# A change to a kernel

A Trainium2 kernel in raw Bass. Each change is traced through the code before it is run; then its result is given, and at the end why.

## The kernel

This version passes the check below. Parts that the changes do not touch are left out, as marked.

~~~python
import concourse.bass as bass
from concourse import mybir
from contextlib import ExitStack
F32 = mybir.dt.float32
BF16 = mybir.dt.bfloat16
ALU = mybir.AluOpType
ACT = mybir.ActivationFunctionType
AX = mybir.AxisListType
P = 128
C = 256
CK = C // P
CH = 512
TT = CH // P
HEADS, KVH, HD = 16, 4, 16
REP = HEADS // KVH
KW = KVH * HD
NE = 8
DI, DS, DTR = 512, 16, 16
DM = DI // P
TAPS = 4
HALO = TAPS - 1
WIN = CH + 2 * HALO
UNITS = DM * DS
class Phase:
# ... lines 25 to 28 left out
    def sb(self, name, shape, dtype=F32):
        return self.ctx.enter_context(self.nc.sbuf_tensor(f"{self.tag}_{name}", shape, dtype))
    def sem(self, name):
        self.sems.append(self.nc.alloc_semaphore(f"{self.tag}_{name}"))
        return self.sems[-1]
    def __exit__(self, *exc):
        if exc[0] is None:
# ... lines 36 to 39 left out
def looped(eng, n, body):
    if n > 1:
        with eng.Fori(0, n - 1) as i:
            body(i, False)
    body(n - 1, True)
def hold(eng, sem, value, passed):
    eng.wait_ge(sem, value)
    eng.sem_inc(passed, 1)
def rows(ap, i):
    return ap[bass.ds(i * CH, CH), :].rearrange("(t p) c -> p t c", p=P)
def cols(ap, i):
    return ap[:, bass.ds(i * CH, CH)].rearrange("(m p) t -> p m t", p=P)
def make_constants(nc, ident):
    with Phase(nc, "const") as ph:
        made = ph.sem("made")
        with nc.Block() as block:
            @block.gpsimd
            def _(pool):
                nc.gpsimd.memset(ident[:, :], 0.0).then_inc(made, 1)
                pool.wait_ge(made, 1)
                nc.gpsimd.affine_select(out=ident[:, :], in_=ident[:, :], compare_op=ALU.not_equal, fill=1.0,
                                        base=0, pattern=[[-1, P]], channel_multiplier=1).then_inc(made, 1)
                pool.wait_ge(made, 2)
def ffn_in(nc, tag, psum, ident, x, t_out, qp, kp, v_out, w_norm, wqT, wkT, wvT, B, S):
    NC = S // CH
    n_chunks = B * NC
    STORES = 16 * (TT + 3 * (CK + 1))
    with Phase(nc, tag) as ph:
        sb, sem = ph.sb, ph.sem
# ... lines 69 to 88 left out
        dve_passed, sp_passed = sem("dve_passed"), sem("sp_passed")
# ... lines 90 to 92 left out
        stored = sem("stored")
        with nc.Block() as block:
            @block.sync
            def _(sp):
# ... lines 97 to 101 left out
                def chunk(i, last):
                    if not last:
# ... lines 104 to 108 left out
                    b, token = i // NC, bass.ds((i % NC) * CH, CH)
                    for t in range(TT):
                        sp.dma_start(v_out[bass.ds(b * KVH, KVH), bass.ds((i % NC) * CH + t * P, P), :]
                                     .rearrange("g p d -> p g d"),
                                     vs[:, t, :].rearrange("p (g d) -> p g d", g=KVH)).then_inc(stored, 16)
                    for part, done in enumerate((high, mid, low)):
                        sp.wait_ge(done, 2 * (i + 1))
                        for m in range(CK):
                            heads = bass.ds(b * HEADS + m * (P // HD), P // HD)
                            sp.dma_start(qp[heads, part, :, token], q3[:, part, m, :]).then_inc(stored, 16)
                        sp.dma_start(kp[bass.ds(b * KVH, KVH), part, :, token], k3[:, part, :]).then_inc(stored, 16)
                looped(sp, n_chunks, chunk)
                sp.wait_ge(t_stored, 16 * n_chunks)
                sp.wait_ge(stored, STORES * n_chunks)
            @block.vector
            def _(dve):
                def norm(i):
# ... lines 126 to 128 left out
                    hold(dve, stats, 2 * TT * i + TT, dve_passed)
# ... lines 130 to 151 left out
                def split(i):
                    dve.wait_ge(q_ps, i + 1)
                    dve.wait_ge(high, 2 * i + 1)
                    nc.vector.tensor_tensor(qr[:, :, :], psum[:, 2:4, :], q3[:, 0, :, :], ALU.subtract).then_inc(rest, 1)
                    dve.wait_ge(high, 2 * i + 2)
                    nc.vector.tensor_tensor(kr[:, :], psum[0:KW, 4, :], k3[:, 0, :], ALU.subtract).then_inc(rest, 1)
                    dve.wait_ge(stored, STORES * i)
                    dve.wait_ge(mid, 2 * i + 1)
                    nc.vector.tensor_tensor(q3[:, 2, :, :], qr[:, :, :], q3[:, 1, :, :], ALU.subtract).then_inc(low, 1)
                    dve.wait_ge(mid, 2 * i + 2)
                    nc.vector.tensor_tensor(k3[:, 2, :], kr[:, :], k3[:, 1, :], ALU.subtract).then_inc(low, 1)
                norm(0)
                def chunk(i, last):
                    if not last:
                        norm(i + 1)
                    split(i)
                looped(dve, n_chunks, chunk)
            @block.tensor
            def _(pe):
                pe.wait_ge(w_in, 64)
                def chunk(i, last):
                    pe.wait_ge(aT_sb, CK * i)
                    for t in range(TT):
                        pe.wait_ge(a_ready, TT * i + t + 1)
                        for k in range(CK):
                            ins = nc.tensor.transpose(psum[:, k, t * P:(t + 1) * P], an[:, t, k * P:(k + 1) * P],
                                                      ident[:, :])
                    ins.then_inc(aT_ps, 1)
# ... lines 180 to 182 left out
                    for m in range(CK):
                        for k in range(CK):
                            ins = nc.tensor.matmul(psum[:, 2 + m, :], wq[:, k, m * P:(m + 1) * P], aT[:, k, :],
                                                   start=k == 0, stop=k == CK - 1)
                    ins.then_inc(q_ps, 1)
                    for k in range(CK):
                        ins = nc.tensor.matmul(psum[0:KW, 4, :], wk[:, k, :], aT[:, k, :],
                                               start=k == 0, stop=k == CK - 1)
                    ins.then_inc(k_ps, 1)
                    for t in range(TT):
                        for k in range(CK):
                            ins = nc.tensor.matmul(psum[:, 5, t * KW:(t + 1) * KW], aT[:, k, t * P:(t + 1) * P],
                                                   wv[:, k, :], start=k == 0, stop=k == CK - 1)
                    ins.then_inc(v_ps, 1)
                looped(pe, n_chunks, chunk)
            @block.scalar
            def _(act):
# ... lines 200 to 204 left out
                def chunk(i, last):
# ... lines 206 to 209 left out
                    if not last:
                        root(i + 1)
                    act.wait_ge(q_ps, i + 1)
                    act.wait_ge(stored, STORES * i)
                    nc.scalar.activation(q3[:, 0, :, :], psum[:, 2:4, :], ACT.Copy).then_inc(high, 1)
                    act.wait_ge(k_ps, i + 1)
                    nc.scalar.activation(k3[:, 0, :], psum[0:KW, 4, :], ACT.Copy).then_inc(high, 1)
                    act.wait_ge(v_ps, i + 1)
                    nc.scalar.activation(vs[:, :, :], psum[:, 5, 0:TT * KW].rearrange("p (t n) -> p t n", n=KW),
                                         ACT.Copy).then_inc(v_ready, 1)
                    act.wait_ge(rest, 2 * i + 1)
                    nc.scalar.activation(q3[:, 1, :, :], qr[:, :, :], ACT.Copy).then_inc(mid, 1)
                    act.wait_ge(rest, 2 * i + 2)
                    nc.scalar.activation(k3[:, 1, :], kr[:, :], ACT.Copy).then_inc(mid, 1)
                root(0)
                looped(act, n_chunks, chunk)
PARTS = 6 * HD
SROWS = PARTS + 3
VW = 32
NEG = -3.0e38
def attention(nc, tag, psum, ident, qp, kp, v_in, ao, B, S):
    NT_Q = S // P
# ... lines 232 to 296 stand in the diff
                        src = qp[bass.ds(it * REP, REP), 0:n, :, :]
                        sp.dma_start(q[row:row + n * HD, :, :], src.rearrange("h p d t -> (p d) h t")).then_inc(loaded[par], 16)
                        for r in range(n):
                            sp.dma_start(k[row + r * HD:row + (r + 1) * HD, :],
                                         kp[bass.ds(it, 1), 3 - n, :, :].rearrange("o d t -> (o d) t")).then_inc(loaded[par], 16)
                        row += n * HD
                    sp.dma_start(v[:, :, 0:HD], v_in[bass.ds(it, 1), :, :].rearrange("o (n p) d -> p (o n) d", p=P)
                                 ).then_inc(loaded[par], 16)
                def put_maxima(it, par):
# ... lines 306 to 335 stand in the diff
                            hold(pool, e_ready, E0 + 2 * (it * NB + s + 1), pool_passed)
                            part = E[:, s % PB, :, off:off + P]
                            nc.gpsimd.affine_select(out=part, in_=part, compare_op=ALU.is_ge, fill=0.0, base=0,
                                                    pattern=[[0, REP], [1, P]], channel_multiplier=-1).then_inc(masked, 1)
                phase_steps(pool, step)
# ... lines 341 to 413 stand in the diff
                        off = max(diag(s), 0) * P
                        def score(h):
                            if h % 2 == 0:
                                pe.wait_ge(e_ready, E0 + 2 * (it * NB + s) + h // 2 - 1)
                            ins = nc.tensor.matmul(psum[:, h, off:CH], k[:, kb * P:(kb + 1) * P],
# ... lines 419 to 447 stand in the diff
                    act.wait_ge(mT_ps, it + 1)
                    act.wait_ge(m_in, 48 * it)
                    nc.scalar.activation(m3[:, 0, :], psum[0:MROWS, turn_bank(("max", 0)), 0:P], ACT.Copy).then_inc(m_high, 1)
                def split_middle(it):
                    act.wait_ge(m_rest, it + 1)
                    nc.scalar.activation(m3[:, 1, :], mr[:, :], ACT.Copy).then_inc(m_mid, 1)
# ... lines 454 to 460 stand in the diff
                            act.wait_ge(s_ps, 2 * (it * NB + s) + hp + 1)
                            if hp == 0:
# ... lines 463 to 503 stand in the diff
                    dve.wait_ge(m_mid, it + 1)
                    nc.vector.tensor_tensor(m3[:, 2, :], mr[:, :], m3[:, 1, :], ALU.subtract).then_inc(m_low, 1)
                def normalise(it, qb):
                    dve.wait_ge(oT_ps, it * NQB + qb + 1)
                    o = psum[:, turn_bank(("out", qb)), :].rearrange("p (t h d) -> p t h d", t=TT, h=REP)
                    dve.wait_ge(normed, it * NQB + qb)
                    nc.vector.reciprocal(rec[:, :, :], o[:, :, :, HD]).then_inc(recip, 1)
                    dve.wait_ge(recip, it * NQB + qb + 2)
                    dve.wait_ge(stored, 16 * (it * NQB + qb))
                    nc.vector.tensor_tensor(on[:, :, :, :], o[:, :, :, 0:HD],
                                            rec[:, :, :].unsqueeze(3).to_broadcast([P, TT, REP, HD]), ALU.mult
                                            ).then_inc(normed, 1)
                dve.wait_ge(recip, 1)
                for s in range(NB):
# ... lines 518 to 535 stand in the diff
    ADDED0 = 6
    with Phase(nc, tag) as ph:
        sb, sem = ph.sb, ph.sem
        aos = sb("aos", [P, TT, C])
        ts = sb("ts", [P, TT, C])
        xs = [sb(f"xs{p}", [P, TT, C]) for p in range(2)]
        h = [sb(f"h{p}", [P, TT, C]) for p in range(2)]
        un = sb("un", [P, TT, C])
        aT = sb("aT", [P, CK, CH])
        uT = [sb(f"uT{p}", [P, CK, CH]) for p in range(2)]
        acc = sb("acc", [P, 2, C])
        res = sb("res", [P, TT, C])
        sq = sb("sq", [P, C])
        ss, va, ri, rs = (sb(n, [P, TT]) for n in ("ss", "va", "ri", "rs"))
        lg, ex, sel = (sb(n, [P, TT, NE]) for n in ("lg", "ex", "sel"))
        comb = [sb(f"comb{p}", [P, TT, NE]) for p in range(2)]
        gt, ge, gl, gu, above = (sb(n, [P, TT, NE, NE]) for n in ("gt", "ge", "gl", "gu", "above"))
# ... lines 553 to 560 left out
        w_in, ones, masks, sp_passed = sem("w_in"), sem("ones"), sem("masks"), sem("sp_passed")
# ... lines 562 to 566 left out
        e_ps, added, r_ready, stored = sem("e_ps"), sem("added"), sem("r_ready"), sem("stored")
        BANK_A, BANK_O, BANK_L, BANKS_E = 0, 2, 2, (4, 5, 6, 7)
        def phase_steps(eng, step):
            if n_chunks > 2:
                with eng.Fori(0, n_chunks // 2 - 1) as j:
# ... lines 572 to 575 left out
        with nc.Block() as block:
            @block.sync
            def _(sp):
                def load(i, par, first=False):
                    if not first:
                        hold(sp, aT_ps, i, sp_passed)
                        hold(sp, h_ready, 2 * i, sp_passed)
                    sp.dma_start(aos[:, :, :], rows(ao, i)).then_inc(at_in, 16)
                    sp.dma_start(ts[:, :, :], rows(t_in, i)).then_inc(at_in, 16)
                    if not first:
                        sp.wait_ge(r_ready, TT * (i - 1))
                    sp.dma_start(xs[par][:, :, :], rows(x, i)).then_inc(x_in[par], 16)
                load(0, 0, True)
# ... lines 589 to 593 left out
                def step(i, par, nxt):
                    if nxt:
                        load(i + 1, 1 - par)
                    sp.wait_ge(r_ready, TT * (i + 1))
                    sp.dma_start(rows(x_out, i), res[:, :, :]).then_inc(stored, 16)
                phase_steps(sp, step)
                sp.wait_ge(stored, 16 * n_chunks)
            @block.gpsimd
            def _(pool):
# ... lines 603 to 608 left out
            def _(pe):
                pe.wait_ge(w_in, 80)
                def project(i):
                    pe.wait_ge(at_in, 32 * (i + 1))
                    pe.wait_ge(uT_sb, CK * i)
                    for t in range(TT):
                        for k in range(CK):
                            ins = nc.tensor.transpose(psum[:, BANK_A + k, t * P:(t + 1) * P],
                                                      aos[:, t, k * P:(k + 1) * P], ident[:, :])
                    ins.then_inc(aT_ps, 1)
                    pe.wait_ge(aT_sb, CK * (i + 1))
                    pe.wait_ge(l_sb, i)
                    for t in range(TT):
                        o = psum[:, BANK_O + t // 2, (t % 2) * C:(t % 2 + 1) * C]
                        for k in range(CK):
                            ins = nc.tensor.matmul(o, aT[:, k, t * P:(t + 1) * P], wo[:, k, :],
                                                   start=k == 0, stop=k == CK - 1)
                        if t % 2:
                            ins.then_inc(o_ps, 1)
                def gate(i, par):
                    for t in range(TT):
                        pe.wait_ge(u_ready, TT * i + t + 1)
                        for k in range(CK):
                            ins = nc.tensor.transpose(psum[:, BANK_A + k, t * P:(t + 1) * P],
                                                      un[:, t, k * P:(k + 1) * P], ident[:, :])
                    ins.then_inc(uT_ps, 1)
                    pe.wait_ge(uT_sb, CK * (i + 1))
                    for t in range(TT):
                        for k in range(CK):
                            ins = nc.tensor.matmul(psum[:, BANK_L, t * NE:(t + 1) * NE], uT[par][:, k, t * P:(t + 1) * P],
                                                   wg[:, k, :], start=k == 0, stop=k == CK - 1)
                    ins.then_inc(l_ps, 1)
                def experts(i, par, tiles):
                    for t in tiles:
                        for e in range(NP):
                            n = t * NP + e
                            pe.wait_ge(added, ADDED0 + TT * NE * i + 2 * (n - 3))
                            for k in range(CK):
                                ins = nc.tensor.matmul(psum[:, BANKS_E[n % 4], :], uT[par][:, k, t * P:(t + 1) * P],
                                                       we[:, k, 2 * e:2 * e + 2, :], start=k == 0, stop=k == CK - 1)
                            ins.then_inc(e_ps, 1)
                project(0)
                gate(0, 0)
                def step(i, par, nxt):
                    if nxt:
                        project(i + 1)
                    experts(i, par, range(0, TT - 1))
                    if nxt:
                        gate(i + 1, 1 - par)
                    experts(i, par, range(TT - 1, TT))
                phase_steps(pe, step)
            @block.scalar
            def _(act):
                act.wait_ge(w_in, 80)
                def first(i, par):
# ... lines 664 to 677 left out
                    if not (isinstance(i, int) and i < 2):
                        act.wait_ge(e_ps, TT * NP * (i - 1))
# ... lines 680 to 684 left out
                first(0, 0)
                def step(i, par, nxt):
                    if nxt:
                        first(i + 1, 1 - par)
                phase_steps(act, step)
            @block.vector
            def _(dve):
# ... lines 692 to 694 left out
                def normalise(i, par):
                    for n in range(2):
                        dve.wait_ge(o_ps, 2 * i + n + 1)
                        dve.wait_ge(at_in, 32 * (i + 1))
                        nc.vector.tensor_tensor(h[par][:, 2 * n:2 * n + 2, :],
                                                psum[:, BANK_O + n, :].rearrange("p (t c) -> p t c", t=2),
# ... lines 701 to 709 left out
                def choose(i, par):
                    done = [0]
                    def did(ins):
                        ins.then_inc(gated, 1)
# ... lines 714 to 721 left out
                    did(nc.vector.reduce_max(best[:, :], lg[:, :, :], AX.X))
# ... lines 723 to 729 left out
                    did(nc.vector.reduce_sum(rank[:, :, :], above[:, :, :, :], AX.X))
# ... lines 731 to 733 left out
                    did(nc.vector.reduce_sum(den[:, :], lg[:, :, :], AX.X))
                    did(nc.vector.reciprocal(rden[:, :], den[:, :]))
                    if not (isinstance(i, int) and i < 2):
# ... lines 737 to 739 left out
                    assert done[0] == GATE
                def add_experts(i, par, tiles):
                    dve.wait_ge(comb_ready, i + 1)
                    for t in tiles:
                        for e in range(NE):
                            n = t * NE + e
                            if e % 2 == 0:
                                dve.wait_ge(e_ps, TT * NP * i + n // 2 + 1)
# ... lines 748 to 752 left out
                        if t == 0:
                            dve.wait_ge(x_in[par], 16 * (i // 2 + 1))
                            dve.wait_ge(stored, 16 * i)
# ... lines 756 to 758 left out
                normalise(0, 0)
                choose(0, 0)
                def step(i, par, nxt):
                    add_experts(i, par, range(0, 1))
                    if nxt:
                        normalise(i + 1, 1 - par)
                    add_experts(i, par, range(1, TT))
                    if nxt:
                        choose(i + 1, 1 - par)
                phase_steps(dve, step)
def mamba_in(nc, tag, psum, ident, x, base, xp, zs, w_norm, b_norm, inT, B, S):
    NC = S // CH
    n_chunks = B * NC
    with Phase(nc, tag) as ph:
        sb, sem = ph.sb, ph.sem
# ... lines 774 to 787 left out
        dve_passed, sp_passed = sem("dve_passed"), sem("sp_passed")
        s_ready, a_ready, b_ready, b_stored = sem("s_ready"), sem("a_ready"), sem("b_ready"), sem("b_stored")
        aT_ps, aT_sb, x_ps, z_ps = sem("aT_ps"), sem("aT_sb"), sem("x_ps"), sem("z_ps")
        x_ready, z_ready, stored, zeroed = sem("x_ready"), sem("z_ready"), sem("stored"), sem("zeroed")
        with nc.Block() as block:
            @block.sync
            def _(sp):
# ... lines 795 to 799 left out
                for b in range(B):
                    for at in (0, HALO + S):
                        sp.dma_start(xp[:, b, at:at + HALO].rearrange("(m p) t -> p m t", p=P), zero[:, :, :]).then_inc(zeroed, 16)
                def chunk(i, last):
# ... lines 804 to 809 left out
                    sp.dma_start(xp[:, bass.ds(i // NC, 1), bass.ds((i % NC) * CH + HALO, CH)]
                                 .rearrange("(m p) o t -> p m (o t)", p=P), xo[:, :, :]).then_inc(stored, 16)
                    hold(sp, z_ready, DM * (i + 1), sp_passed)
                    sp.dma_start(cols(zs, i), zo[:, :, :]).then_inc(stored, 16)
                looped(sp, n_chunks, chunk)
                sp.wait_ge(b_stored, 16 * n_chunks)
                sp.wait_ge(stored, 32 * n_chunks)
                sp.wait_ge(zeroed, 1 + 32 * B)
            @block.vector
            def _(dve):
# ... lines 820 to 858 left out
            def _(pe):
                pe.wait_ge(w_in, 48)
                def chunk(i, last):
                    pe.wait_ge(aT_sb, CK * i)
                    for t in range(TT):
                        pe.wait_ge(a_ready, TT * i + t + 1)
                        for k in range(CK):
                            ins = nc.tensor.transpose(psum[:, k, t * P:(t + 1) * P], an[:, t, k * P:(k + 1) * P],
# ... lines 867 to 869 left out
                    for m in range(DM):
                        for half, bank, read, made in ((0, 2, x_ready, x_ps), (1, 4, z_ready, z_ps)):
                            if not (isinstance(i, int) and i == 0 and m < 2):
                                pe.wait_ge(read, DM * i + m - 1)
                            at = half * DI + m * P
                            for k in range(CK):
                                ins = nc.tensor.matmul(psum[:, bank + m % 2, :], wi[:, k, at:at + P], aT[:, k, :],
# ... lines 877 to 885 left out
            def _(act):
# ... lines 887 to 905 left out
def mamba_scan(nc, tag, psum, ident, reverse, xp, zs, y_other, y_out, conv_w, conv_b, xprojT, dtT, dt_b, a_log, d_w, B, S):
    NC = S // CH
    N = B * NC
    BC = 2 * DS
# ... lines 910 to 912 left out
    BANK_A = 4
    bank = lambda n: 6 + n % 2
# ... lines 915 to 921 left out
    with Phase(nc, tag) as ph:
        sb, sem = ph.sb, ph.sem
# ... lines 924 to 946 left out
        sp_passed, dve_passed = sem("sp_passed"), sem("dve_passed")
        w_in, made, a_exp, a_neg = sem("w_in"), sem("made"), sem("a_exp"), sem("a_neg")
# ... lines 949 to 953 left out
        zeroed, y_read, stored = sem("zeroed"), sem("y_read"), sem("stored")
# ... lines 955 to 958 left out
        def in_steps(eng, step, start=None):
# ... lines 960 to 968 left out
                def load(i):
                    at = place(i)
                    sp.dma_start(win[:, :, :], xp[:, bass.ds(at // NC, 1), bass.ds((at % NC) * CH, WIN)]
                                 .rearrange("(m p) o t -> p m (o t)", p=P)).then_inc(win_in, 16)
                def store(i):
                    hold(sp, y_ready, DM * (i + 1), sp_passed)
                    sp.dma_start(cols(y_out, place(i)), yo[:, :, :]).then_inc(stored, 16)
# ... lines 976 to 981 left out
                def step(i, par, pending, put_off):
                    hold(sp, taps, DM * HALO * (i + 1), sp_passed)
                    load(i + 1)
                    if pending:
                        store(i - 1)
                    if reverse:
                        hold(sp, y_ready, DM * i, sp_passed)
                        sp.dma_start(zi[:, :, :], cols(zs, place(i))).then_inc(z_in, 16)
                        hold(sp, y_added, DM * (i + 1), sp_passed)
                        sp.dma_start(yi[:, :, :], cols(y_other, place(i + 1))).then_inc(y_in, 16)
                    if not put_off:
                        store(i)
# ... lines 994 to 1011 left out
                def step(i, par, pending, put_off):
                    for k, (n, m) in enumerate(UNIT):
                        pool.wait_ge(scanned, UNITS * i + k + 1)
                        if m == 0:
                            pool.wait_ge(c_sb, DS * i + n + 1)
                        pool.wait_ge(summed, SUM0 + UNITS * i + k - GB + 1)
                        nc.gpsimd.tensor_tensor(hc[:, k % GB, :], h[:, k % HB, :], cs[:, n % CB, :], ALU.mult).then_inc(hc_ready, 1)
                        if K_DU <= k < K_DU + 2 * DM and (k - K_DU) % 2 == 0:
                            times_u(i + 1, 1 - par, (k - K_DU) // 2)
# ... lines 1021 to 1113 left out
                    def split(at):
                        act.wait_ge(xp_ps, i + 1)
                        act.wait_ge(bc_rest, i)
                        nc.scalar.activation(xd[:, :], psum[0:BC + DTR, at, :], ACT.Copy).then_inc(xd_sb, 1)
                        act.wait_ge(xd_sb, i + 1)
                        nc.scalar.activation(bc[par][0:BC, :], xd[0:BC, :], ACT.Copy).then_inc(bc_high, 1)
# ... lines 1120 to 1205 left out
                    def split():
                        dve.wait_ge(bc_high, i + 1)
                        nc.vector.tensor_tensor(rest[:, :], xd[0:BC, :], bc[par][0:BC, :], ALU.subtract).then_inc(bc_rest, 1)
                        dve.wait_ge(bc_rest, i + 1)
                        nc.vector.tensor_copy(mid0[:, :], rest[:, :]).then_inc(made, 1)
# ... lines 1211 to 1277 left out
        sb, sem = ph.sb, ph.sem
# ... lines 1279 to 1282 left out
        w_in, loaded = sem("w_in"), [sem("loaded_even"), sem("loaded_odd")]
        o_ps, added, stored = sem("o_ps"), sem("added"), sem("stored")
# ... lines 1285 to 1291 left out
                def load(i, par, at):
                    sp.dma_start(ys[par][:, :, :], cols(y_in, at)).then_inc(loaded[par], 16)
                    sp.dma_start(bs[par][:, :, :], rows(base, at)).then_inc(loaded[par], 16)
# ... lines 1295 to 1297 left out
                def step(i, par):
                    sp.wait_ge(added, 2 * (i + 1))
                    sp.dma_start(rows(x_out, i), res[:, :, :]).then_inc(stored, 16)
                    load(i + 2, par, (i + 2) % n_chunks)
# ... lines 1302 to 1308 left out
                def step(i, par):
                    pe.wait_ge(loaded[par], 32 * (i // 2 + 1))
                    pe.wait_ge(added, 2 * i)
                    for t in range(TT):
                        for m in range(DM):
                            ins = nc.tensor.matmul(psum[:, 2 * par + t // 2, (t % 2) * C:(t % 2 + 1) * C],
                                                   ys[par][:, m, t * P:(t + 1) * P], wo[:, m, :], start=m == 0, stop=m == DM - 1)
                        if t % 2:
                            ins.then_inc(o_ps, 1)
# ... lines 1318 to 1320 left out
                def step(i, par):
                    dve.wait_ge(stored, 16 * i)
                    dve.wait_ge(loaded[par], 32 * (i // 2 + 1))
                    for n in range(2):
                        dve.wait_ge(o_ps, 2 * i + n + 1)
                        nc.vector.tensor_tensor(res[:, 2 * n:2 * n + 2, :],
                                                psum[:, 2 * par + n, :].rearrange("p (t c) -> p t c", t=2),
                                                bs[par][:, 2 * n:2 * n + 2, :], ALU.add).then_inc(added, 1)
                phase_steps(dve, step)
def macaron_block(nc, x, out, f, m, B, S):
    NT, N = B * S, B * S // CH
    scratch = lambda name, shape, dtype=F32: nc.dram_tensor(name, shape, dtype, kind="Internal").ap()
# ... lines 1333 to 1336 left out
    ao = scratch("ao", (NT, C))
# ... lines 1338 to 1342 left out
        psum = ctx.enter_context(nc.psum_tensor("psum", [P, 8, CH], F32))
# ... lines 1344 to 1356 left out
def kernel(**inputs):
# ... lines 1358 to 1361 left out
    B, S, _ = a["L0_attn_x"].shape
# ... lines 1363 to 1388 left out
~~~

## The check

Each version is built for the chip and then run in the instruction-level simulator with its race detector on. The run must end, and the outputs must be finite and agree with the reference within bounds. A version can fail by a data race, a semaphore race, a deadlock, NaN or inf, wrong values, a read of memory that it has not written, or a refusal by the build. The simulator fills memory that was never written with NaN and refuses most reads of bytes that still belong to an earlier tile. The race detector takes semaphore waits and drains, with what follows from them, as order. Queue order serves between TensorE's matmuls and transposes, except in the row-tile case below; on another engine it does not order a compute instruction's write after an earlier compute instruction's read, whatever the distance. It also counts as data races, when nothing orders them, two engines on one PSUM bank and 32-partition quadrant, reads included; two matmuls from different row tiles of one tiling mode into one bank and quadrant; and two Pool instructions in which different Q7 cores both read or both write the same 16 partitions, the cores being counted from each operand's start partition. A wait on an engine's compute instruction covers its earlier compute instructions. Most reads of SBUF or PSUM bytes last written under another tensor's name are refused, padding included.

## Change 1, to the kernel above

~~~diff
--- before.py
+++ after.py
@@ -232,65 +232,97 @@
     NQB = S // CH
     N = B * KVH
     MROWS = REP * NT_Q
+    NBUF = 3
+    assert N > 1 and (N - 1) % NBUF == 0
     blocks = [(qb, kb) for qb in range(NQB) for kb in range(TT * (qb + 1))]
-    pieces = [(i, h, c) for i in range(NT_Q) for h in range(REP) for c in range(0, i + 1, TT)]
-    NB, NP = len(blocks), len(pieces)
-    M_START, M_END = NB // 8, NB - max(2, NB // 10)
-    M_TURN = M_END + 1
-    before = [NP * (min(max(s, M_START), M_END) - M_START) // (M_END - M_START) for s in range(NB + 1)]
-    share = [pieces[before[s]:before[s + 1]] for s in range(NB)]
+    NB = len(blocks)
+    pieces = []
+    for i in range(NT_Q):
+        for c in range(0, i + 1, TT):
+            w = min(TT, i + 1 - c) * P
+            per = CH // w
+            pieces += [(i, c, w, range(h, h + per)) for h in range(0, REP, per)]
+    NP = len(pieces)
     PB = 4
     LAG = 2
     E0, PV0 = 1, PB - 1
+    def diag(s):
+        qb, kb = blocks[s]
+        return kb - TT * qb
     def closes(s):
         return s >= 0 and blocks[s][1] == TT * (blocks[s][0] + 1) - 1
+    M_END = NB - 5 if NB >= 10 else 1
+    M_TURN = M_END
+    M_MID = M_TURN + 1
+    span = [CH - max(diag(s), 0) * P + 64 for s in range(NB)]
+    cost = [w * len(heads) + 90 for _, _, w, heads in pieces]
+    before = [0]
+    for s in range(NB):
+        due = sum(cost) * sum(span[:s + 1]) / sum(span[:M_END])
+        n = before[-1]
+        while n < NP and sum(cost[:n + 1]) <= due + 1:
+            n += 1
+        before.append(n)
+    assert before[M_END] == NP
+    share = [pieces[before[s]:before[s + 1]] for s in range(NB)]
     uses = []
     for s in range(NB):
         uses += [("piece", n) for n in range(before[s], before[s + 1])]
-        uses += [("out", blocks[s - LAG - 1][0])] * closes(s - LAG - 1) + [("max", 0)] * (s == M_TURN)
-    uses += [("out", NQB - 1)]
+        back = s - LAG - 1
+        if back >= 0 and closes(back):
+            uses += [("out", blocks[back][0])]
+        elif back < 0 and closes(NB + back):
+            uses += [("out", NQB - 1)]
+        uses += [("max", 0)] * (s == M_TURN)
+    uses += [("gap", 0)] * (-len(uses) % 3)
     place = {use: n for n, use in enumerate(uses)}
     turn_bank = lambda use: 5 + place[use] % 3
-    last_use = lambda use: uses[place[use] - 3] if place[use] >= 3 else None
-    def last_piece(n):
-        return max((j for j in range(n) if turn_bank(("piece", j)) == turn_bank(("piece", n))), default=-1)
-    def diag(s):
-        qb, kb = blocks[s]
-        return kb - TT * qb
+    def out_of(it, qb):
+        return it - 1 if qb == NQB - 1 else it
+    def used_before(it, use):
+        n = place[use] - 3
+        for _ in range(len(uses)):
+            at, kind = (it, uses[n]) if n >= 0 else (it - 1, uses[n + len(uses)])
+            early = isinstance(it, int) and ((kind[0] == "out" and out_of(at, kind[1]) < 0) or at < -1 or (at == -1 and kind[0] == "out"))
+            if kind[0] != "gap" and not early:
+                return at, kind
+            n -= 3
+            if n < -len(uses):
+                return None
+        return None
     with Phase(nc, tag) as ph:
         sb, sem = ph.sb, ph.sem
-        Q = [sb(f"q{p}", [SROWS, REP, S], BF16) for p in range(2)]
-        K = [sb(f"k{p}", [SROWS, S], BF16) for p in range(2)]
-        V = [sb(f"v{p}", [P, S // P, VW]) for p in range(2)]
+        Q = [sb(f"q{p}", [SROWS, REP, S], BF16) for p in range(NBUF)]
+        K = [sb(f"k{p}", [SROWS, S], BF16) for p in range(NBUF)]
+        V = [sb(f"v{p}", [P, S // P, VW]) for p in range(NBUF)]
         E = sb("e", [P, PB, REP, CH])
         O = sb("o", [P, CH])
         on = sb("on", [P, TT, REP, HD])
         rec = sb("rec", [P, TT, REP])
         mask = sb("mask", [P, P], BF16)
         identb = sb("identb", [P, P], BF16)
-        mx = sb("mx", [P, MROWS, NQB])
+        mx = sb("mx", [P, REP, NT_Q, NQB])
         nm = sb("nm", [P, MROWS])
         m3 = sb("m3", [MROWS, 3, P], BF16)
         mr = sb("mr", [MROWS, P])
-        made, loaded = sem("made"), [sem("loaded_even"), sem("loaded_odd")]
+        made, loaded = sem("made"), [sem(f"loaded{p}") for p in range(NBUF)]
         m_ps, m_red, n_max, mT_ps = sem("m_ps"), sem("m_red"), sem("n_max"), sem("mT_ps")
         m_high, m_rest, m_mid, m_low, m_in = sem("m_high"), sem("m_rest"), sem("m_mid"), sem("m_low"), sem("m_in")
         sp_passed, pool_passed, pe_passed = sem("sp_passed"), sem("pool_passed"), sem("pe_passed")
         s_ps, e_ready, masked, pv = sem("s_ps"), sem("e_ready"), sem("masked"), sem("pv")
         o_sb, oT_ps, recip, normed, stored = sem("o_sb"), sem("oT_ps"), sem("recip"), sem("normed"), sem("stored")
         BANK_O = 4
+        LOADS = 160
+        N_MADE = 3 * NBUF + 2
         def phase_steps(eng, step):
-            if N > 2:
-                with eng.Fori(0, N // 2 - 1) as j:
-                    step(j * 2, 0, True, True)
-                    step(j * 2 + 1, 1, True, True)
-            step(N - 2, 0, True, False)
-            step(N - 1, 1, False, False)
+            step(0, 0)
+            with eng.Fori(0, (N - 1) // NBUF) as j:
+                for r in range(1, NBUF + 1):
+                    step(j * NBUF + r, r % NBUF)
         with nc.Block() as block:
             @block.sync
             def _(sp):
                 def load(it, par):
-                    b, g = it // KVH, it % KVH
                     q, k, v = Q[par], K[par], V[par]
                     row = 0
                     for n in (3, 2, 1):
@@ -306,30 +338,37 @@
                     for p_ in range(3):
                         sp.wait_ge((m_high, m_mid, m_low)[p_], it + 1)
                         sp.dma_start(Q[par][PARTS + p_:PARTS + p_ + 1, :, :], m3[:, p_, :]).then_inc(m_in, 16)
-                sp.wait_ge(made, 9)
-                load(0, 0)
-                load(1, 1)
+                def store(it, qb):
+                    b, g = it // KVH, it % KVH
+                    sp.wait_ge(normed, it * NQB + qb + 1)
+                    sp.dma_start(ao[bass.ds(b * S + qb * CH, CH), bass.ds(g * REP * HD, REP * HD)]
+                                 .rearrange("(t p) c -> p t c", p=P),
+                                 on[:, :, :, :].rearrange("p t h d -> p t (h d)")).then_inc(stored, 16)
+                sp.wait_ge(made, N_MADE + 1)
+                for it in range(NBUF - 1):
+                    load(it, it)
                 put_maxima(0, 0)
-                def step(it, par, nxt, ld):
-                    b, g = it // KVH, it % KVH
-                    for qb in range(NQB):
-                        if nxt and qb == NQB - 1:
-                            put_maxima(it + 1, 1 - par)
-                        sp.wait_ge(normed, it * NQB + qb + 1)
-                        sp.dma_start(ao[bass.ds(b * S + qb * CH, CH), bass.ds(g * REP * HD, REP * HD)]
-                                     .rearrange("(t p) c -> p t c", p=P),
-                                     on[:, :, :, :].rearrange("p t h d -> p t (h d)")).then_inc(stored, 16)
-                    if ld:
-                        hold(sp, pv, PV0 + (it + 1) * NB, sp_passed)
-                        load(it + 2, par)
+                def step(it, par):
+                    first = isinstance(it, int)
+                    if not first:
+                        store(it - 1, NQB - 1)
+                        hold(sp, pv, PV0 + it * NB, sp_passed)
+                    load((it + 2) % N, (par + 2) % NBUF)
+                    for qb in range(NQB - 1):
+                        store(it, qb)
+                    put_maxima(it + 1, (par + 1) % NBUF)
                 phase_steps(sp, step)
+                store(N - 1, NQB - 1)
                 sp.wait_ge(stored, 16 * NQB * N)
+                sp.wait_ge(m_in, 48 * (N + 1))
+                for p in range(NBUF):
+                    sp.wait_ge(loaded[p], LOADS * len(range(p, N + 2, NBUF)))
             @block.gpsimd
             def _(pool):
-                pool.wait_ge(made, 8)
+                pool.wait_ge(made, N_MADE)
                 nc.gpsimd.affine_select(out=mask[:, :], in_=mask[:, :], compare_op=ALU.is_ge, fill=NEG, base=0,
                                         pattern=[[-1, P]], channel_multiplier=1).then_inc(made, 1)
-                def step(it, par, nxt, ld):
+                def step(it, par):
                     for s in range(NB):
                         if diag(s) >= 0:
                             off = diag(s) * P
@@ -341,73 +380,71 @@
             @block.tensor
             def _(pe):
                 pe.sem_inc(pv, PV0)
-                pe.wait_ge(made, 9)
+                pe.wait_ge(made, N_MADE + 1)
                 def bank_is_free(it, use):
-                    kind, n = last_use(use) or ("none", 0)
+                    found = used_before(it, use)
+                    if found is None:
+                        return
+                    at, (kind, n) = found
                     if kind == "piece":
-                        pe.wait_ge(m_red, (it + 1) * NP + n + 1)
+                        pe.wait_ge(m_red, (at + 1) * NP + n + 1)
                     elif kind == "out":
-                        pe.wait_ge(normed, it * NQB + n + 1)
+                        pe.wait_ge(normed, out_of(at, n) * NQB + n + 1)
                     elif kind == "max":
-                        pe.wait_ge(m_high, it + 2)
-                        pe.wait_ge(m_rest, it + 2)
-                    elif kind == "none":
-                        pe.wait_ge(m_red, (it + 1) * NP)
-                        pe.wait_ge(m_rest, it + 1)
-                        pe.wait_ge(normed, it * NQB)
+                        pe.wait_ge(m_high, at + 2)
+                        pe.wait_ge(m_rest, at + 2)
                 def maxima(it, par, first, todo, beside=True):
                     q, k = Q[par], K[par]
                     if first == 0 and todo:
-                        pe.wait_ge(loaded[par], 160 * (it // 2 + 1))
-                    for n, (i, h, c) in enumerate(todo, first):
-                        if not beside:
-                            if last_piece(n) >= 0:
-                                pe.wait_ge(m_red, last_piece(n) + 1)
+                        pe.wait_ge(loaded[par], LOADS * (it // NBUF + 1))
+                    for n, (i, c, w, heads) in enumerate(todo, first):
+                        turn = turn_bank(("piece", n))
+                        if beside:
+                            bank_is_free(it - 1, ("piece", n))
                         else:
-                            bank_is_free(it - 1, ("piece", n))
-                        w = min(TT, i + 1 - c) * P
-                        bank = psum[:, turn_bank(("piece", n)), :]
-                        is_diag = c + TT > i
-                        ins = nc.tensor.matmul(bank[:, 0:w], q[0:PARTS, h, i * P:(i + 1) * P], k[0:PARTS, c * P:c * P + w],
-                                               start=True, stop=not is_diag)
-                        if is_diag:
-                            ins = nc.tensor.matmul(bank[:, w - P:w], identb[:, :], mask[:, :], start=False, stop=True)
+                            same = [j for j in range(n) if turn_bank(("piece", j)) == turn]
+                            if same:
+                                pe.wait_ge(m_red, same[-1] + 1)
+                        for j, h in enumerate(heads):
+                            at = psum[:, turn, j * w:(j + 1) * w]
+                            is_diag = c + TT > i
+                            ins = nc.tensor.matmul(at, q[0:PARTS, h, i * P:(i + 1) * P], k[0:PARTS, c * P:c * P + w],
+                                                   start=True, stop=not is_diag)
+                            if is_diag:
+                                ins = nc.tensor.matmul(psum[:, turn, (j + 1) * w - P:(j + 1) * w], identb[:, :], mask[:, :],
+                                                       start=False, stop=True)
                         ins.then_inc(m_ps, 1)
                 def turn_maxima(it):
                     hold(pe, n_max, it + 1, pe_passed)
                     nc.tensor.transpose(psum[0:MROWS, turn_bank(("max", 0)), 0:P], nm[:, :], ident[:, :]).then_inc(mT_ps, 1)
-                def weighted(it, par, s, half):
+                def weighted(it, par, s):
                     qb, kb = blocks[s]
                     off = max(diag(s), 0) * P
-                    lo, hi = max(off, half * CH // 2), (half + 1) * CH // 2
-                    if half == 0:
-                        pe.wait_ge(e_ready, E0 + 2 * (it * NB + s + 1))
-                        if diag(s) >= 0:
-                            n_diag = sum(diag(z) >= 0 for z in range(s + 1))
-                            pe.wait_ge(masked, it * NQB * TT + n_diag)
-                        if kb == 0:
-                            pe.wait_ge(o_sb, it * NQB + qb)
-                    if lo < hi:
-                        for h in range(REP):
-                            ins = nc.tensor.matmul(psum[32 * h:32 * h + VW, BANK_O, lo:hi], V[par][:, kb, :],
-                                                   E[:, s % PB, h, lo:hi], start=kb == 0 and half == 0, stop=closes(s) and half == 1,
-                                                   tile_position=(0, 32 * h))
-                        if half:
-                            ins.then_inc(pv, 1)
-                def turn_output(it, qb, nxt):
+                    pe.wait_ge(e_ready, E0 + 2 * (it * NB + s + 1))
+                    if diag(s) >= 0:
+                        n_diag = sum(diag(z) >= 0 for z in range(s + 1))
+                        pe.wait_ge(masked, it * NQB * TT + n_diag)
+                    if kb == 0:
+                        pe.wait_ge(o_sb, it * NQB + qb)
+                    for h in range(REP):
+                        ins = nc.tensor.matmul(psum[32 * h:32 * h + VW, BANK_O, off:CH], V[par][:, kb, :],
+                                               E[:, s % PB, h, off:CH], start=kb == 0, stop=closes(s),
+                                               tile_position=(0, 32 * h))
+                    ins.then_inc(pv, 1)
+                def turn_output(it, qb, at):
                     pe.wait_ge(o_sb, it * NQB + qb + 1)
-                    if nxt:
-                        bank_is_free(it, ("out", qb))
-                    else:
-                        pe.wait_ge(normed, it * NQB + qb)
+                    bank_is_free(at, ("out", qb))
                     for t in range(TT):
                         ins = nc.tensor.transpose(psum[:, turn_bank(("out", qb)), t * P:(t + 1) * P], O[:, t * P:(t + 1) * P], ident[:, :])
                     ins.then_inc(oT_ps, 1)
                 for s in range(NB):
                     maxima(0, 0, before[s], share[s], beside=False)
                 turn_maxima(0)
-                def step(it, par, nxt, ld):
+                def step(it, par):
                     q, k = Q[par], K[par]
+                    nxt = (par + 1) % NBUF
+                    last = (par + 2) % NBUF
+                    first = isinstance(it, int)
                     pe.wait_ge(m_in, 48 * (it + 1))
                     for s in range(NB):
                         qb, kb = blocks[s]
@@ -419,29 +456,35 @@
                                                    q[:, h, qb * CH + off:(qb + 1) * CH], start=True, stop=True)
                             if h % 2:
                                 ins.then_inc(s_ps, 1)
-                        made_m, n_m, span = 0, len(share[s]) if nxt else 0, 2 * REP
-                        def maxima_up_to(at):
-                            upto = min(n_m, -(-at * n_m // span))
-                            maxima(it + 1, 1 - par, before[s] + made_m, share[s][made_m:upto])
-                            return max(upto, made_m)
-                        for h in range(REP):
-                            made_m = maxima_up_to(h + 1 if h == 0 else h)
-                            score(h)
-                        for half in range(2):
-                            made_m = maxima_up_to(REP + 2 * half)
-                            if s >= LAG:
-                                weighted(it, par, s - LAG, half)
-                        made_m = maxima_up_to(span)
-                        if closes(s - LAG - 1):
-                            turn_output(it, blocks[s - LAG - 1][0], nxt)
-                        if nxt and s == M_TURN:
+                        cut = [before[s] + len(share[s]) * n // 4 for n in range(5)]
+                        def some_maxima(n):
+                            maxima(it + 1, nxt, cut[n], pieces[cut[n]:cut[n + 1]])
+                        score(0)
+                        score(1)
+                        some_maxima(0)
+                        score(2)
+                        score(3)
+                        some_maxima(1)
+                        some_maxima(2)
+                        if s >= LAG:
+                            weighted(it, par, s - LAG)
+                        elif not first:
+                            weighted(it - 1, last, NB + s - LAG)
+                        some_maxima(3)
+                        back = s - LAG - 1
+                        if back >= 0 and closes(back):
+                            turn_output(it, blocks[back][0], it)
+                        elif back < 0 and closes(NB + back) and not first:
+                            turn_output(it - 1, NQB - 1, it)
+                        if s == M_TURN:
                             bank_is_free(it, ("max", 0))
                             turn_maxima(it + 1)
-                    for s in range(NB - LAG, NB):
-                        weighted(it, par, s, 0)
-                        weighted(it, par, s, 1)
-                    turn_output(it, NQB - 1, nxt)
                 phase_steps(pe, step)
+                for s in range(NB - LAG, NB):
+                    weighted(N - 1, (N - 1) % NBUF, s)
+                pe.wait_ge(m_red, (N + 1) * NP)
+                pe.wait_ge(m_rest, N + 1)
+                turn_output(N - 1, NQB - 1, N)
             @block.scalar
             def _(act):
                 def split_high(it):
@@ -454,7 +497,8 @@
                 act.sem_inc(e_ready, E0)
                 split_high(0)
                 split_middle(0)
-                def step(it, par, nxt, ld):
+                def step(it, par):
+                    first = isinstance(it, int)
                     for s in range(NB):
                         off = max(diag(s), 0) * P
                         for hp in range(2):
@@ -463,41 +507,45 @@
                                 act.wait_ge(pv, PV0 + it * NB + s - PB + 1)
                             nc.scalar.activation(E[:, s % PB, 2 * hp:2 * hp + 2, off:CH], psum[:, 2 * hp:2 * hp + 2, off:CH],
                                                  ACT.Exp, scale=HD ** -0.5).then_inc(e_ready, 1)
-                        if closes(s - LAG):
+                        if s >= LAG and closes(s - LAG):
                             output(it, s - LAG)
-                        if nxt and s == M_TURN:
+                        elif s < LAG and closes(NB + s - LAG) and not first:
+                            output(it - 1, NB + s - LAG)
+                        if s == M_TURN:
                             split_high(it + 1)
+                        if s == M_MID:
                             split_middle(it + 1)
-                    output(it, NB - 1)
                 def output(it, s):
                     qb = blocks[s][0]
                     act.wait_ge(pv, PV0 + it * NB + s + 1)
                     act.wait_ge(oT_ps, it * NQB + qb)
                     nc.scalar.activation(O[:, :], psum[:, BANK_O, :], ACT.Copy).then_inc(o_sb, 1)
                 phase_steps(act, step)
+                output(N - 1, NB - 1)
             @block.vector
             def _(dve):
-                for p in range(2):
+                for p in range(NBUF):
                     nc.vector.memset(V[p][:, :, HD:VW], 0.0).then_inc(made, 1)
                     nc.vector.memset(K[p][PARTS:SROWS, :], 1.0).then_inc(made, 1)
-                dve.wait_ge(made, 4)
-                for p in range(2):
+                dve.wait_ge(made, 2 * NBUF)
+                for p in range(NBUF):
                     nc.vector.memset(V[p][:, :, HD:HD + 1], 1.0).then_inc(made, 1)
                 nc.vector.memset(mask[:, :], 0.0).then_inc(made, 1)
                 nc.vector.tensor_copy(identb[:, :], ident[:, :]).then_inc(made, 1)
-                nc.vector.memset(mx[:, :, :], NEG).then_inc(recip, 1)
+                nc.vector.memset(mx[:, :, :, :], NEG).then_inc(recip, 1)
                 def reduce(it, first, todo):
-                    for n, (i, h, c) in enumerate(todo, first):
+                    for n, (i, c, w, heads) in enumerate(todo, first):
                         dve.wait_ge(m_ps, it * NP + n + 1)
                         if n == 0:
                             dve.wait_ge(n_max, it)
-                        w = min(TT, i + 1 - c) * P
-                        nc.vector.reduce_max(mx[:, h * NT_Q + i, c // TT:c // TT + 1], psum[:, turn_bank(("piece", n)), 0:w],
+                        nc.vector.reduce_max(mx[:, heads[0]:heads[-1] + 1, i, c // TT],
+                                             psum[:, turn_bank(("piece", n)), 0:len(heads) * w].rearrange("p (h w) -> p h w", w=w),
                                              AX.X).then_inc(m_red, 1)
                 def negate(it):
                     dve.wait_ge(m_red, (it + 1) * NP)
                     dve.wait_ge(mT_ps, it)
-                    nc.vector.tensor_reduce(nm[:, :], mx[:, :, :], AX.X, ALU.max, negate=True).then_inc(n_max, 1)
+                    nc.vector.tensor_reduce(nm[:, :], mx[:, :, :, :].rearrange("p h i c -> p (h i) c"), AX.X, ALU.max,
+                                            negate=True).then_inc(n_max, 1)
                 def split(it):
                     dve.wait_ge(m_high, it + 1)
                     nc.vector.tensor_tensor(mr[:, :], psum[0:MROWS, turn_bank(("max", 0)), 0:P], m3[:, 0, :], ALU.subtract).then_inc(m_rest, 1)
@@ -518,18 +566,21 @@
                     reduce(0, before[s], share[s])
                 negate(0)
                 split(0)
-                def step(it, par, nxt, ld):
+                def step(it, par):
+                    first = isinstance(it, int)
                     for s in range(NB):
-                        if nxt:
-                            reduce(it + 1, before[s], share[s])
-                        if closes(s - LAG - 1):
-                            normalise(it, blocks[s - LAG - 1][0])
-                        if nxt and s == M_END - 1:
+                        reduce(it + 1, before[s], share[s])
+                        back = s - LAG - 1
+                        if back >= 0 and closes(back):
+                            normalise(it, blocks[back][0])
+                        elif back < 0 and closes(NB + back) and not first:
+                            normalise(it - 1, NQB - 1)
+                        if s == M_END - 1:
                             negate(it + 1)
-                    if nxt:
-                        split(it + 1)
-                    normalise(it, NQB - 1)
+                        if s == M_MID:
+                            split(it + 1)
                 phase_steps(dve, step)
+                normalise(N - 1, NQB - 1)
 def ffn_out(nc, tag, psum, ident, ao, t_in, x, x_out, w_norm, woT, gateT, expT, n_chunks):
     NP = NE // 2
     GATE = 13
~~~

### Trace

1. The hunks in order.
 - Hunk 1, setup: `NBUF = 3`, the assert on N, `pieces` as (i, c, w, heads), `M_END`, `M_TURN`, `M_MID`, `before`/`share` by cost, `uses` padded with gaps, `out_of`, `used_before`, three Q/K/V buffers, `mx` 4-D, `loaded[3]`, `LOADS`, `N_MADE`, and a new `phase_steps`.
 - Hunk 2, SP and Pool: `store`, three-deep `load`, `put_maxima(it + 1)`, final waits; Pool waits for `N_MADE`.
 - Hunk 3, PE: `bank_is_free`, `maxima` with several heads per bank (banks 5 to 7), `weighted` undivided, `turn_output(it, qb, at)`.
 - Hunk 4, PE step: maxima between scores, the last two blocks' `weighted` and the last output moved into the next step, plus a tail.
 - Hunks 5 and 6, ACT: `output` moved likewise, `split_middle` at `M_MID`.
 - Hunk 6, DVE setup: memsets for three buffers, `reduce` over several heads, 4-D `negate`.
 - Hunk 7, DVE step: `normalise` moved, `split` at `M_MID`, tail `normalise(N - 1, NQB - 1)`.

2. Trips. `step(0, 0)` is followed by `Fori(0, (N - 1) // NBUF)` with r = 1..3. `looped` shows the end is exclusive. For N = 4 there is one trip, it = 1, 2, 3, with par 1, 2, 0, which is it % 3. The line that gives B and S only reads the input's shape, which is not shown. N = 4 or 16 meets the assert and N = 8 would not, so B is not decidable here.

3. Startup counts. DVE increments `made` 6 times, then 3, then 2, which is 11 = `N_MADE`. Pool adds the 12th. SP and PE wait for 12. The ones memset on `V[..., HD]` follows a wait for 6. Consistent.

4. Loads. Per load there are 3 Q DMAs, 3+2+1 K DMAs and 1 V DMA, so 10 × 16 = 160 = `LOADS`. Loads 0 and 1 come before step 0, and step it issues it+2 into buffer (it+2)%3. Could that overwrite something in use? The buffer last served it-1, and `hold(sp, pv, PV0 + it * NB, sp_passed)` waits for all of its `weighted` matmuls, with the earlier scores on PE covered too. For N = 4 the loads number 6, two per buffer, and the tail waits for 320 on each. Sound.

5. E slots. NB is 4, 12, 24 or 40, a multiple of `PB = 4`. ACT's wait `PV0 + it*NB + s - PB + 1` equals g for global block g, so g-3 weighted blocks have finished, including g-4, the slot's former user. PE runs `weighted` two blocks late, also across steps. The exp for block g never needs a later weighted block, so no cycle arises here.

6. Bank O. At s = 1 of step it, PE does `weighted(it - 1, last, NB - 1)` and ACT does `output(it - 1, NB - 1)`. At s = 2, block 0 waits `o_sb >= it * NQB`, which that output supplies. `last = (par + 2) % 3` is the buffer of it-1. Ordered.

7. Several heads in one bank. For i = 0, w = 128 and four heads fill 512 columns; for w = 256, two do. Each head runs its start matmul, then its mask matmul, before the next head's start. The Trainium skill's PSUM page says that start clears the bank's bits but not its data, so a finished neighbour keeps its values. `reduce` takes [P, heads, w] into a [P, heads] slice of `mx`, which matches `REP, NT_Q, NQB`. No group is broken.

8. Maxima turn. `before[M_END] == NP` puts every piece at s ≤ M_END-1; DVE negates there, PE turns at `M_TURN`, ACT takes the high part there, and DVE `split` and ACT `split_middle` run at `M_MID`. Could ACT's wait for `m_rest` block DVE's preceding `normalise`? That one needs `oT_ps` from PE at the same s, and the `o_sb` for it was given by ACT one s earlier. No cycle.

9. Bank rotation inside the steps. In step it, a piece calls `bank_is_free(it, ...)`. A found piece n at `at = it` asks `m_red >= (it + 1) * NP + n + 1`. DVE has NP from the prologue and NP from each step before it, so this is exactly piece n of the current step. For step 0, at = -1 gives n+1, a prologue piece; outputs at -1 and the absent `("out", NQB - 1)` at 0 are skipped by `early`. The gap padding keeps banks aligned over steps. Correct within steps.

10. The PE tail. After step N-1 come two weighted blocks, `pe.wait_ge(m_red, (N + 1) * NP)`, the `m_rest` wait, and `turn_output(N - 1, NQB - 1, N)`. DVE's `reduce` calls are the prologue and steps 0..N-1, so the total of `m_red` is (N+1)·NP and the first wait can be met. `turn_output` then calls `bank_is_free(N, ("out", NQB - 1))`. Does that look into a step N that never runs?

11. Values for S = 512: NT_Q = 4, and the pieces are 1 + 2 + 4 + 4 = 11. NB = 4 and `M_END = 1`, so all 11 are at s = 0. `uses` holds pieces 0..10, max at 11, out at 12, then gaps. `place[out] = 12` gives n = 9 ≥ 0, so `at, kind = (N, ("piece", 9))`. `early` needs a negative `out_of` or at ≤ -1; at is N, so it is false. The returned wait is `m_red >= (N + 1) * 11 + 10`. With N = 4 that is 65, while DVE only ever makes 55.

12. Values for S = 1024: the pieces are 1+2+4+4+5+6+8+8 = 38, and `M_END = 7`. Spans are 576, 448, 320, 192, 576, 576, 576, which sum to 3264; the first three give 1344, about 41 percent of the cost. Many pieces therefore lie before the out use at s = 2, and the use three places back is again a piece of "step N". PE asks for more than 39·N-independent slack can give: (N+1)·38 + n + 1 against a total of (N+1)·38. Correction of that wording: the total is simply (N+1)·38, and the wait exceeds it by n + 1 ≥ 1. Larger S puts still more pieces in front.

13. Could another increment fill it? The printed `m_red` increment is only in `reduce`, and the DVE body after the prologue is printed: it ends with `normalise(N - 1, NQB - 1)`, which waits `oT_ps >= N * NQB`. That increment comes from the blocked transposes. SP then waits for `normed` in `store(N - 1, NQB - 1)`. Every engine stops behind PE.

14. Weighing. The loads, E slots, bank O and the in-step rotation close on printed waits. The tail wait is unsatisfiable on every schedule, for each S computed. The assert on N would precede it only for a B that is not shown. The forecast is a hang: PE waits for ever on `m_red` before the last output transpose.

Verdict before the run: it deadlocks (chance of passing: 4 in 100).

### Result

The version deadlocked.

~~~text
DeadlockException: Deadlock detected!
simulate(): machine quiescent with 13 timeline(s) still parked — deadlock:
  The program has branches, so an instruction said to be still to come may never run.
  Core 0: PE is stuck at I-7016 (Matmult, kernel.py:438): ffn1_att_m_red (Sem105) is 2380 and must be >= 2389. Everything found on this core that adds to it has run; DVE I-11380 (TensorReduce, kernel.py:541) is the last in program order.
  Core 0: PL is stuck at I-11414 (EventSemaphore, just before kernel.py:36): barrier_Pool_Activation_PE_DVE_SP_gather (Sem96) is 1 and must be >= 4. SP I-11411 (Drain) would add 1, but comes 4 instructions after I-943, where SP is stuck; 70 more instructions would add to it.
  Core 0: ACT is stuck at I-11406 (EventSemaphore, just after kernel.py:522): barrier_Pool_Activation_PE_DVE_SP_release (Sem97) is 0 and must be >= 1. PL I-11415 (EventSemaphore, just before kernel.py:36) would add 4, but comes 1 instruction after I-11414, where PL is stuck; 17 more instructions would add to it.
  Core 0: DVE is stuck at I-11395 (EventSemaphore, just before kernel.py:558): ffn1_att_oT_ps (Sem121
~~~

## Trying a fix

Steps 10 to 13 hold. PE's 2389 is `(N + 1) * NP + 9` with N = 16, NP = 140: piece 8 of step N, while `ffn1_att_m_red` ends at 2380. The tail must wait for real users; its two waits lack only earlier outputs, `normed >= it * NQB + qb`.

~~~diff
--- before.py
+++ after.py
@@ -434,5 +434,8 @@
                 def turn_output(it, qb, at):
                     pe.wait_ge(o_sb, it * NQB + qb + 1)
-                    bank_is_free(at, ("out", qb))
+                    if at is None:
+                        pe.wait_ge(normed, it * NQB + qb)
+                    else:
+                        bank_is_free(at, ("out", qb))
                     for t in range(TT):
                         ins = nc.tensor.transpose(psum[:, turn_bank(("out", qb)), t * P:(t + 1) * P], O[:, t * P:(t + 1) * P], ident[:, :])
@@ -485,5 +488,5 @@
                 pe.wait_ge(m_red, (N + 1) * NP)
                 pe.wait_ge(m_rest, N + 1)
-                turn_output(N - 1, NQB - 1, N)
+                turn_output(N - 1, NQB - 1, None)
             @block.scalar
             def _(act):
~~~

DVE reaches 2380 and every earlier `normalise` without the last transposes, so the tail waits can be met. With `m_red`, `m_rest` and `normed` complete up to that point, all earlier readers of the three banks are done, whichever bank the output takes. The last `normed` increment needs the tail's own transposes, so it cannot run ahead of the wait. The remaining risk is a race or a wrong value elsewhere in the rewritten pipeline that the hang hid. Chance of passing: 85 in 100.

The patched version passed the check.

The pass confirms that replacing the look into step N ends the hang; the patched version was not run on a chip. The patch cures the fault and gives up no overlap. "Steps 10 to 13 hold" overlooks step 12's false sentence on larger S. "lack only earlier outputs" is false: `m_rest >= N + 1` comes from DVE's last `split`, after those `normalise` calls, so the `normed` wait adds no order.

## Why change 1 failed

A semaphore wait above the total of all increments never ends, whatever the schedule. The rule follows from the code, and the Trainium skill's page on debugging hangs lists unsatisfiable semaphore waits as a cause, so a chip would hang too (not run). Before the change, `turn_output` took `nxt`; in the last step it skipped `bank_is_free` and, after its wait on `o_sb`, waited on `normed` instead.

The trace in hindsight. The forecast of a hang was right. Steps 10, 11 and 13 decided it, with step 12's excess of n + 1. A statement in step 12 is false: "Larger S puts still more pieces in front". By the cost and span formulas, 15 pieces precede the output use at S = 1024, but 11 at S = 2048, as at S = 512. Its phrase "39·N-independent slack" has no meaning and is corrected there. The doubt in step 2 is settled: 2380 fits N = 16 with S = 2048, which meets the assert.

To carry over. When a loop's last stage moves to an epilogue that reuses a helper for "the previous user of this bank", evaluate the helper at the index that the epilogue passes, here one past the last step, and compare each resulting wait with the total number of increments.
